# A change to a kernel

A Trainium2 kernel in raw Bass. Each change is traced through the code before it is run; then its result is given, and at the end why.

## The inputs

The reference program's inputs, by name, type and shape:

~~~text
x: float32 [128, 64, 1024]
itok_B_0_7: int32 [128]
itok_B_2182_4065: int32 [128]
itok_B_78_3631: int32 [128]
_lenS: int32 [128]
L0_cond_W_sess: float32 [8, 64, 128]
L0_cond_b_sess: float32 [8, 128]
L0_cond_W2: float32 [128, 64]
L0_cond_b2: float32 [64]
L1_cond_log_dt: float32 [64]
L1_cond_C: float32 [64, 64, 2]
L1_cond_log_A_real: float32 [64, 64]
L1_cond_A_imag: float32 [64, 64]
L1_cond_D: float32 [64]
~~~

## The kernel

This version passes the check below. Parts that the changes do not touch are left out, as marked.

~~~python
import math
from contextlib import ExitStack
import concourse.bass as bass
from concourse import mybir
ALU = mybir.AluOpType
ACT = mybir.ActivationFunctionType
AX_X = mybir.AxisListType.X
F32 = mybir.dt.float32
F16 = mybir.dt.float16
I32 = mybir.dt.int32
P = 128
SCALE = 256.0
UNSCALE = 1.0 / (SCALE * SCALE)
MAGIC = 12582912.0
TWO_PI_PARTS = (6.28125, 0.0019353071795864769)
LN2_PARTS = (0.693359375, -2.12194440054691e-04)
PI_BELOW = 3.1415925
LOWEST = -87.0
TWICE_SIN_HALF = (1.0176144365843791e-08, -3.095157979216937e-06, 0.0005208156304236139, -0.04166664486098041,
                  0.999999995696675)
COS_HALF = (-2.543995175047166e-10, 9.671914653951473e-08, -2.1700562699592253e-05, 0.0026041647592272,
            -0.12499999838779512, 0.9999999997790227)
# ... lines 23 to 39 left out
):
    B, H, T = x.shape
    S, _, HID = W_sess.shape
    N = A_imag.shape[1]
    assert B == P and HID == P and 2 * H == P and 2 * N == P
    HALF = T // 2
    PAIRS = B // 2
    NB = T // P
    CHUNK = 256
    CHUNKS = T // CHUNK
    PER = CHUNK // P
    TA = TB = 16
    BASES = (1, 4, 16, 64, 256)
    assert TA * TB == CHUNK and HALF == 512 and CHUNKS == 4 and PER == 2
    KROW = CHUNK + P
    S_SCALE = 16.0
    C_SCALE = SCALE * SCALE / S_SCALE
    x1_dram = nc.dram_tensor("x1_scratch", (H, B, T), F32).ap()
    k_dram = nc.dram_tensor("k_bounce", (H, CHUNK), F32).ap()
    k_scratch = nc.dram_tensor("k_halves", (2, H, KROW), F16)
    halves_dram = k_scratch.ap()
    NX = 8
    NW = 12
    XS = 12
    XO = XS - NX
    NS = 4
    NT = 4
    KG = 4
    HG = H // KG
    AHEAD = 3
    with ExitStack() as ctx:
        def sb(name, shape, dt):
            return ctx.enter_context(nc.sbuf_tensor(name, shape, dt))
        def sem(name):
            return ctx.enter_context(nc.semaphore(name))
        psum = ctx.enter_context(nc.psum_tensor("psum", [P, 8, HALF], F32))
# ... lines 76 to 98 left out
        zeros16 = sb("zeros16", [H, P], F16)
# ... lines 100 to 111 left out
        pow_c = sb("pow_c", [P, 4, 4, H], F32)
        pow_s = sb("pow_s", [P, 4, 4, H], F32)
# ... lines 114 to 118 left out
        outer = sb("outer", [P, H, TA], F32)
# ... lines 120 to 133 left out
        xt = sb("xt", [P, XS, T], F32)
# ... lines 135 to 162 left out
        s_bias = sem("s_bias")
# ... lines 164 to 173 left out
        s_parC = sem("s_parC")
# ... lines 175 to 190 left out
        o_ready = sem("o_ready")
        x1_ready = sem("x1_ready")
        t_loaded = [sem(f"t_loaded{n}") for n in range(NT)]
        c_loaded = [sem(f"c_loaded{n}") for n in range(NX)]
        out_stored = [sem(f"out_stored{n}") for n in range(NX)]
        c_last = sem("c_last")
        turned = sem("turned")
        u_hi_done = sem("u_hi_done")
# ... lines 199 to 207 left out
        in_split = sem("in_split")
        out_hi_done = sem("out_hi_done")
        out_split = sem("out_split")
        turn_made = sem("turn_made")
        state_made = sem("state_made")
        state_hi_done = sem("state_hi_done")
        state_split = sem("state_split")
        act_passed = sem("act_passed")
        pool_passed = sem("pool_passed")
        dve_passed = sem("dve_passed")
        tmp_done = sem("tmp_done")
        def hid_banks(s, j):
            at = 2 * (s % 2) if j == 0 else 4
            return psum[:, at:at + 2, :]
        mlp_banks = psum[:, 6:8, :]
        def flat(banks):
            return banks.rearrange("p a n -> p (a n)")
        def turn_bank(q):
            return psum[:, q, :]
        def y_bank(h, half):
            return psum[:, 2 + 2 * (h % 2) + half, :]
        def state_bank(c):
            at = 0 if c < 2 else B
            return psum[:, 6 if c == 0 else 7, at:at + B]
        in_bank = psum[:, 6, 0:CHUNK]
        mask = iota_t[:]
        small_col = {}
        def sm(name):
            if name not in small_col:
                small_col[name] = len(small_col)
            return small[:, small_col[name], :]
        kpsum = psum[:, 6, 0:HG * TB].rearrange("p (h b) -> p h b", b=TB)
        TRIG_PAIR = 8
        K_PAIR = 48
        SPLIT_PAIR = 56
        TOEP_PAIR = 59
        SHARE_PAIR = 40
        CSTEPS = H // NX
        EARLY = 2
        def parts_of(h):
            return 5 if h == 0 else 6 if h < EARLY else 2 if h < PARTED else 1
        PARTED = 5
        def by_dve(p):
            return p >= SHARE_PAIR and p % 2 == 1
        def act_halves(p):
            return p + 1 if p < SHARE_PAIR else SHARE_PAIR + (p - SHARE_PAIR) // 2 + 1
        def dve_halves(p):
            return (p - SHARE_PAIR) // 2 + 1
        def stored(p):
            return x1_stored[p % XS], 32 * (p // XS + 1)
        def load_rows(queue, h, begin, end):
            queue.dma_start(xt[begin:end, XO + h, :], x1_dram[h, begin:end, :]).then_inc(c_loaded[h], 16)
        block = ctx.enter_context(nc.Block())
        @block.sync
        def _(sp):
            for n, src in enumerate((channel_counts, session_ids, seq_lens)):
                sp.dma_start(ids_i[:, n, :], src.rearrange("(a b) -> a b", a=1)).then_inc(s_ids, 16)
            def load_x(p):
                sp.dma_start(xt[:, p % XS, :], x[2 * p:2 * p + 2].rearrange("b c t -> (b c) t")).then_inc(x_loaded[p % XS], 16)
            def store_x1(p):
                for j in range(2):
                    sp.dma_start(x1_dram[:, 2 * p + j:2 * p + j + 1, :].rearrange("c b t -> (c b) t"),
                                 xt[j * H:(j + 1) * H, p % XS, :]).then_inc(x1_stored[p % XS], 16)
            w_flat = w_tab[:].rearrange("p s h d -> p (s h d)")
            def offsets(at, n):
                _, values = nc.values_load_multi_w_load_instructions(
                    w_offset[0:1, 1, at:at + n], engines=[mybir.EngineType.SP],
                    min_val=0, max_val=(S - 1) * 2 * HID,
                    skip_runtime_bounds_check_because="w_offset is clamped to the table where it is made")
                return values
            def load_w(p, at):
                sp.dma_start(w_second[H:P, p % NW, :, :].rearrange("p h d -> p (h d)"),
                             w_flat[:, bass.ds(at, 2 * HID)]).then_inc(w_loaded[p % NW], 16)
            def stage1():
                for p in range(PAIRS):
                    if p % NX == 1 and p + NW - 1 < PAIRS:
                        at = offsets(p + NW - 1, min(NX, PAIRS - (p + NW - 1)))
                    if p == TRIG_PAIR:
                        store_zeros()
                    if p == K_PAIR + 2:
                        store_turned()
                    if p == K_PAIR + 4:
                        load_turned()
                    sp.wait_ge(x1_ready, 2 * p + 2)
                    if PAIRS - 4 <= p < PAIRS - 2:
                        for h in range(EARLY):
                            copy_rows(h, p)
                    store_x1(p)
                    q = p + XS - 2
                    if p >= 2 and q < PAIRS:
                        sp.wait_ge(*stored(q - XS))
                        load_x(q)
                    if p >= 1 and p + NW - 1 < PAIRS:
                        load_w(p + NW - 1, at[(p - 1) % NX])
                    if p == SPLIT_PAIR + 1:
                        store_kernel()
                    if TOEP_PAIR <= p < TOEP_PAIR + 2:
                        if p == TOEP_PAIR:
                            sp.wait_ge(s_kstored, 64)
                        load_toeplitz(p - TOEP_PAIR, p - TOEP_PAIR)
                    if p == PAIRS - 3:
                        for n in range(PAIRS - NX, PAIRS - 4):
                            sp.wait_ge(*stored(n))
                        for h in range(EARLY):
                            load_rows(sp, h, 2 * (PAIRS - NX), 2 * (PAIRS - 4))
                    if p == PAIRS - 1:
                        for h in range(EARLY + 1, PARTED):
                            load_rows(sp, h, 0, 2 * (PAIRS - NX))
            def store_turned():
                sp.wait_ge(s_kraw, 1)
                for g in range(KG):
                    sp.dma_start(k_dram[g * HG:(g + 1) * HG].rearrange("h (a b) -> a h b", b=TB),
                                 k_raw[g * 32:g * 32 + TA]).then_inc(s_kbounce, 16)
            def load_turned():
                sp.wait_ge(s_kbounce, 16 * KG)
                sp.dma_start(k_rows[:], k_dram).then_inc(s_krow, 16)
            def store_kernel():
                sp.wait_ge(s_ksplit, 1)
                for half, src in enumerate((k_hi, k_lo)):
                    sp.dma_start(halves_dram[half, :, 0:CHUNK], src[:]).then_inc(s_kstored, 16)
            def store_zeros():
                sp.wait_ge(s_zeros, 1)
                for half in range(2):
                    sp.dma_start(halves_dram[half, :, CHUNK:KROW], zeros16[:]).then_inc(s_kstored, 16)
            def load_toeplitz(h, slot):
                row = halves_dram[:, bass.ds(h, 1), :]
                sp.dma_start(toep[:, slot % NT, :, :], bass.AP(k_scratch, row.offset, [[1, P], [H * KROW, 2], [1, CHUNK]])
                             ).then_inc(t_loaded[slot % NT], 16)
            def copy_rows(h, p):
                sp.dma_start(xt[2 * p:2 * p + 2, XO + h, :], xt[h:H + h + 1:H, p % XS, :]).then_inc(c_loaded[h], 16)
            load_x(0)
            for ap, src in ((par[:, 0:N], log_A_real), (par[:, N:2 * N], A_imag),
                            (par[:, 2 * N:4 * N], C.rearrange("h n z -> h (n z)")), (ex[:, 0, :], log_dt.partition_broadcast(P))):
                sp.dma_start(ap, src).then_inc(s_par, 16)
            load_x(1)
            sp.wait_ge(s_offset, 1)
            at = offsets(0, NX)
            load_x(2)
            sp.dma_start(w2_sb[:], W2).then_inc(s_small, 16)
            sp.wait_ge(s_wsplit, 1)
            load_w(0, at[0])
            for j in range(2):
                sp.dma_start(b2_col[j * H:(j + 1) * H, :], b2.rearrange("(s a) -> s a", a=1)).then_inc(s_small, 16)
            load_w(1, at[1])
            sp.dma_start(d_col[:], D.rearrange("(s a) -> s a", a=1)).then_inc(s_small, 16)
            load_w(2, at[2])
            for p in range(3, NX):
                load_x(p)
                load_w(p, at[p])
            sp.dma_start(len_i[:], conv_lens.rearrange("(b a) -> b a", a=1)).then_inc(s_lens, 16)
            at = offsets(NX, NW - NX)
            for p in range(NX, NW):
                load_x(p)
                load_w(p, at[p - NX])
            stage1()
            def load_channel(h, slot):
                sp.dma_start(xt[:, XO + slot, :], x1_dram[bass.ds(h, 1)].rearrange("a b t -> (a b) t")).then_inc(c_loaded[slot], 16)
            def store_out(h, slot):
                sp.dma_start(out[:, bass.ds(h, 1), :].rearrange("b a t -> (b a) t"), xt[:, XO + slot, :]).then_inc(out_stored[slot], 16)
            def stage2_step(i, first, last):
                for s in range(NX):
                    h = i * NX + s
                    if last and s == NX - 1:
                        for half in range(2):
                            sp.wait_ge(out_ready, 2 * h + 1 + half)
                            cols = slice(half * HALF, (half + 1) * HALF)
                            sp.dma_start(out[:, h, cols], xt[:, XO + s, cols]).then_inc(out_stored[s], 16)
                    else:
                        sp.wait_ge(out_ready, 2 * h + 2)
                        store_out(h, s)
                    if not (last and s > 0) and not (first and s == 0):
                        nxt = (s + NX - 1) % NX
                        sp.wait_ge(out_stored[nxt], 16 * (i + (1 if s > 0 else 0)))
                        load_channel(h + NX - 1, nxt)
                    if not (last and s + NT >= NX):
                        load_toeplitz(h + NT, s)
            for p in range(PAIRS - 4, PAIRS):
                sp.wait_ge(*stored(p))
            for h in range(EARLY, PARTED):
                load_rows(sp, h, 2 * (PAIRS - NX), 2 * PAIRS)
            for h in range(PARTED, NX):
                load_channel(h, h)
                if h - PARTED < NT - 2:
                    load_toeplitz(h - PARTED + 2, h - PARTED + 2)
            stage2_step(0, True, False)
            with sp.Fori(1, CSTEPS - 1) as i:
                stage2_step(i, False, False)
            stage2_step(CSTEPS - 1, False, True)
            for s in range(NX):
                sp.wait_ge(out_stored[s], 16 * (CSTEPS + (1 if s == NX - 1 else 0)))
        @block.gpsimd
        def _(pool):
            nc.gpsimd.iota(iota_t[:], pattern=[[1, T]], base=0, channel_multiplier=0,
                           allow_small_or_imprecise_dtypes=True).then_inc(s_iota, 1)
            for n, base in enumerate(BASES):
                nc.gpsimd.memset(times[:, n:n + 1], float(base)).then_inc(s_iota, 1)
            nc.gpsimd.iota(part_index[:], pattern=[[0, 1]], base=0, channel_multiplier=1,
                           allow_small_or_imprecise_dtypes=True).then_inc(s_iota, 1)
            nc.gpsimd.memset(ident[:], 0.0).then_inc(s_ident0, 1)
            pool.wait_ge(s_ident0, 1)
            nc.gpsimd.affine_select(out=ident[:], in_=ident[:], compare_op=ALU.not_equal, fill=1.0, base=0,
                                    pattern=[[-1, P]], channel_multiplier=1).then_inc(s_ident, 1)
            done = [0]
            def link(ins):
                done[0] += 1
                ins.then_inc(s_pool, 1)
                pool.wait_ge(s_pool, done[0])
            mul = lambda o, a, b: nc.gpsimd.tensor_tensor(o, a, b, ALU.mult)
            add = lambda o, a, b: nc.gpsimd.tensor_tensor(o, a, b, ALU.add)
            sub = lambda o, a, b: nc.gpsimd.tensor_tensor(o, a, b, ALU.subtract)
            line = lambda o, a, m, c: nc.gpsimd.tensor_scalar(o, a, m, c, ALU.mult, ALU.add)
            shifted = lambda o, a, c, m: nc.gpsimd.tensor_scalar(o, a, c, m, ALU.add, ALU.mult)
            scaled = lambda o, a, m: nc.gpsimd.tensor_scalar(o, a, m, 1.0, ALU.mult, ALU.mult)
            pool.wait_ge(s_parC, 1)
            pool.wait_ge(s_par, 64)
            link(scaled(ex[:, 1, :], parT[:, 0, :], 1.0))
# ... lines 424 to 446 left out
            def over_times(v):
                return (v.unsqueeze(1).to_broadcast([P, 5, H]), times[:].unsqueeze(2).to_broadcast([P, 5, H]))
# ... lines 449 to 456 left out
            def polynomial(o, a, factors):
                link(line(o, a, factors[0], factors[1]))
                for c in factors[2:]:
                    link(mul(o, o, a))
                    link(shifted(o, o, c, 1.0))
# ... lines 462 to 470 left out
            for part in LN2_PARTS:
                link(scaled(turns, tab_k[:], -part))
                link(add(tab_re[:], tab_re[:], turns))
            polynomial(turns, tab_re[:], [1.0 / math.factorial(n) for n in range(7, -1, -1)])
            link(shifted(tab_re[:].bitcast(I32), tab_k[:], 127.0, float(1 << 23)))
            link(mul(tab_re[:], turns, tab_re[:]))
            scaled(ident2[:], ident[:, 0:N], 1.0)
            nc.gpsimd.memset(pow_c[:, :, 3, :], 1.0)
            link(nc.gpsimd.memset(pow_s[:, :, 3, :], 0.0))
            link(add(ident2[:], ident2[:], ident[:, N:P]))
            scaled(sm("sin"), tab_im[:, 0, :], 1.0)
            link(mul(tab_c[:], tab_c[:], tab_c[:]))
            link(scaled(sm("sin2"), tab_c[:, 0, :], 0.25))
            mul(tab_im[:], tab_im[:], tab_re[:])
            link(line(tab_c[:], tab_c[:], -0.5, 1.0))
            link(mul(tab_c[:], tab_c[:], tab_re[:]))
            one_c, one_s = tab_c[:, 0:4, :], tab_im[:, 0:4, :]
            scaled(pow_c[:, :, 2, :], one_c, 1.0)
            link(scaled(pow_s[:, :, 2, :], one_s, 1.0))
            for k in (1, 0):
                less_c, less_s = pow_c[:, :, k + 1, :], pow_s[:, :, k + 1, :]
                mul(pow_c[:, :, k, :], less_c, one_c)
                mul(pow_t[:], less_s, one_s)
                link(mul(pow_s[:, :, k, :], less_s, one_c))
                link(sub(pow_c[:, :, k, :], pow_c[:, :, k, :], pow_t[:]))
                link(mul(pow_t[:], less_c, one_s))
                link(add(pow_s[:, :, k, :], pow_s[:, :, k, :], pow_t[:]))
            def spread(dst_c, dst_s, base):
                shape = [P, H // 4, 4, 4]
                quarters = [slice(q * (H // 4), (q + 1) * (H // 4)) for q in range(4)]
                by_low = lambda t, hs: t[:, base, :, hs].rearrange("p k h -> p h k").unsqueeze(2).to_broadcast(shape)
                by_high = lambda t, hs: t[:, base + 1, :, hs].rearrange("p k h -> p h k").unsqueeze(3).to_broadcast(shape)
                split = lambda t, hs: t[:, hs].rearrange("p h (x y) -> p h x y", y=4)
                for a, b, dst, join in ((pow_c, pow_s, dst_c, sub), (pow_s, pow_c, dst_s, add)):
                    for hs in quarters:
                        mul(split(dst, hs), by_low(a, hs), by_high(pow_c, hs))
                        ins = mul(split(outer, hs), by_low(b, hs), by_high(pow_s, hs))
                    link(ins)
                    for hs in quarters:
                        ins = join(dst[:, hs], dst[:, hs], outer[:, hs])
                    link(ins)
            def in_quarters(op, *operands):
                for q in range(4):
                    ins = op(*(v[:, q * (H // 4):(q + 1) * (H // 4)] for v in operands))
                return ins
            def by_halves(dst, top, bottom, sign):
                link(in_quarters(lambda o, a: scaled(o, a, 1.0), dst[0:N], top[0:N]))
                link(in_quarters(lambda o, a: scaled(o, a, sign), dst[N:P], bottom[N:P]))
            spread(near_c[:, :, 1:], near_s[:, :, 1:], 0)
            scaled(near_c[:, :, 0], tab_c[:, 2, :], 1.0)
            link(scaled(near_s[:, :, 0], tab_im[:, 2, :], 1.0))
            by_halves(emat[:], near_c[:, :, 1:], near_s[:, :, 1:], 1.0)
            spread(far_c[:], far_s[:], 2)
# ... lines 524 to 529 left out
            sub(sm("er"), sm("er"), sm("sin2"))
            link(scaled(sm("ei"), sm("ei"), 0.5))
            scaled(sm("inv"), sm("inv"), 4.0)
            mul(sm("zr"), sm("er"), sm("a_re"))
            mul(sm("zr2"), sm("ei"), a_im)
# ... lines 535 to 585 left out
            def make_tables(i, s, first):
# ... lines 587 to 589 left out
                def near(t):
                    row = t[:, bass.ds(h, 1), 0:TB]
                    return bass.AP(row.tensor, row.offset, [row.ap[0], [1, 2], [0, TA], [1, TB]])
# ... lines 593 to 611 left out
                mul(turn_tab[:, at].rearrange("p f (k n) -> p (f k) n", n=N),
                    turn_hl[:, bass.ds(h, 1)].rearrange("p a f k -> p (a f k)").unsqueeze(2).to_broadcast([P, 4, N]),
                    ident2[:].unsqueeze(1).to_broadcast([P, 4, N])).then_inc(turn_made, 1)
                pool.wait_ge(gen_made, h + 1)
                pool.sem_inc(pool_passed, 1)
                scaled(out_tab[:, at, 0, :], gen[:, at, 0, :], C_SCALE).then_inc(out_hi_done, 1)
            for s in range(NX):
                make_tables(0, s, True)
# ... lines 620 to 623 left out
        def _(act):
            act.dma_start(ws_raw[:], W_sess.rearrange("s c d -> c s d")).then_inc(s_wraw, 16)
            act.dma_start(bs_sb[:], b_sess).then_inc(s_bs, 16)
            def split_hi(p):
                act.wait_ge(x_loaded[p % XS], 16 * (p // XS + 1))
                if p >= NS:
                    act.wait_ge(h_ready, p - NS + 1)
                act.sem_inc(act_passed, 1)
                nc.scalar.activation(xs[:, p % NS, 0, :], xt[:, p % XS, :], ACT.Copy,
                                     scale=channel_scale[:, p:p + 1]).then_inc(hi_by_act, 1)
            def evacuate_kernel():
                act.wait_ge(s_kmm, 1)
                nc.scalar.activation(k_raw[:], kpsum, ACT.Copy).then_inc(s_kraw, 1)
            def stage1(begin, end):
                for p in range(begin, end):
                    act.wait_ge(h_ready, p + 1)
                    if p >= 2:
                        act.wait_ge(o_ready, 2 * p - 2)
                    for j in (1, 0):
                        act.sem_inc(act_passed, 1)
                        nc.scalar.activation(hid[:, p % 2, j, :], flat(hid_banks(p, j)), ACT.Gelu,
                                             bias=bias_all[:, 2 * p + j:2 * p + j + 1],
                                             scale=UNSCALE).then_inc(gelu_done, 1)
                        if p == K_PAIR and j == 1:
                            evacuate_kernel()
                    if p + AHEAD < PAIRS and not by_dve(p + AHEAD):
                        split_hi(p + AHEAD)
                    if p == PAIRS - 4:
                        for n in range(PAIRS - XS, PAIRS - NX):
                            act.wait_ge(*stored(n))
                    if PAIRS - 4 <= p < PAIRS - 4 + EARLY + 1:
                        load_rows(act, p - (PAIRS - 4), 0, 2 * (PAIRS - NX))
            def copy_last_rows():
                for p in (PAIRS - 2, PAIRS - 1):
                    act.wait_ge(x1_ready, 2 * p + 2)
                    for h in range(EARLY):
                        done = c_last if h == 0 and p == PAIRS - 1 else c_loaded[h]
                        act.dma_start(xt[2 * p:2 * p + 2, XO + h, :], xt[h:H + h + 1:H, p % XS, :]).then_inc(done, 16)
            act.wait_ge(s_zeros, 1)
            nc.scalar.activation(warm[:], zeros16[:, 0:1], ACT.Gelu)
            act.wait_ge(s_wraw, 16)
            nc.scalar.activation(w_tab[:, :, 0, :], ws_raw[:], ACT.Copy, scale=SCALE).then_inc(s_whi, 1)
            act.wait_ge(s_scale, 1)
            for p in range(AHEAD):
                split_hi(p)
            act.wait_ge(s_bias, 1)
            stage1(0, TRIG_PAIR)
            act.wait_ge(s_re, 1)
            nc.scalar.activation(sm("t_step"), sm("re"), ACT.Tanh, scale=0.5).then_inc(s_trig, 1)
            stage1(TRIG_PAIR, PAIRS)
            copy_last_rows()
            def split_u(i, s, q):
                h = i * NX + s
                act.wait_ge(turned, 2 * h + q + 1)
                act.sem_inc(act_passed, 1)
                nc.scalar.activation(u_hi[:, s % 2, q * (NB // 2):(q + 1) * (NB // 2), :].rearrange("p k b -> p (k b)"),
                                     turn_bank(q), ACT.Copy, scale=SCALE).then_inc(u_hi_done, 1)
            def split_in(i, s):
                h = i * NX + s
                act.wait_ge(gen_turned, h + 1)
                nc.scalar.activation(in_tab[:, s % 2, 0].rearrange("p k m -> p (k m)"), in_bank, ACT.Copy,
                                     scale=SCALE).then_inc(in_hi_done, 1)
            def split_state(h, s, c):
                act.wait_ge(state_made, 3 * h + c + 1)
                nc.scalar.activation(state[:, s % 2, c, 0, :], state_bank(c), ACT.Copy,
                                     scale=S_SCALE * UNSCALE).then_inc(state_hi_done, 1)
            def unscale(h, s, half):
                act.wait_ge(conv_done, 2 * h + 2 - half)
                nc.scalar.activation(y_bank(s, half), y_bank(s, half), ACT.Copy, scale=UNSCALE).then_inc(y_scaled, 1)
            def step2(i, first, last):
# ... lines 694 to 718 left out
        def _(dve):
            chain = [0]
            def link(ins):
                chain[0] += 1
                ins.then_inc(s_chain, 1)
                dve.wait_ge(s_chain, chain[0])
            V = nc.vector
            V.memset(zeros16[:], 0.0).then_inc(s_zeros, 1)
            V.memset(ones_row[:], 1.0).then_inc(s_ones, 1)
            dve.wait_ge(s_iota, 7)
# ... lines 729 to 750 left out
            def spread_parameters():
                dve.wait_ge(s_par, 64)
                c_parts = par[:, 2 * N:4 * N].rearrange("h (n z) -> h n z", z=2)
                for k, v in enumerate((par[:, 0:N], par[:, N:2 * N], c_parts[:, :, 0], c_parts[:, :, 1])):
                    ins = V.tensor_copy(par2[:, k], v.unsqueeze(1).to_broadcast([H, 2, N]))
                ins.then_inc(s_par2, 1)
            def take_parameters():
                dve.wait_ge(s_parT, 1)
                V.tensor_copy(parT[:], psum[:, 6, 0:4 * H].rearrange("p (k h) -> p k h", k=4)).then_inc(s_parC, 1)
            def find_shortest():
                link(V.tensor_reduce(seq_min[:, 0:1], ids_f[:, 2, :], AX_X, ALU.min))
                link(V.tensor_copy(seq_min_i[:], seq_min[:, 0:1]))
            def reciprocals():
                dve.wait_ge(s_abs2, 1)
                dve.wait_ge(s_trig, 1)
                link(V.tensor_scalar(sm("one_minus_t"), sm("t_step"), -1.0, 1.0, ALU.mult, ALU.add))
                V.reciprocal(sm("inv"), sm("abs2"))
                V.reciprocal(sm("inv_t"), sm("one_minus_t")).then_inc(s_inv, 1)
            def split_hi(p):
                dve.wait_ge(h_ready, p - NS + 1)
                dve.wait_ge(x_loaded[p % XS], 16 * (p // XS + 1))
                dve.sem_inc(dve_passed, 1)
                V.tensor_scalar(xs[:, p % NS, 0, :], xt[:, p % XS, :], channel_scale[:, p:p + 1], None,
                                ALU.mult).then_inc(hi_by_dve, 1)
            def split_lo(p):
                if by_dve(p):
                    dve.wait_ge(hi_by_dve, dve_halves(p))
                else:
                    dve.wait_ge(hi_by_act, act_halves(p))
                V.scalar_tensor_tensor(out=xs[:, p % NS, 1, :], in0=xt[:, p % XS, :],
                                       scalar=channel_scale[:, p:p + 1], in1=xs[:, p % NS, 0, :],
                                       op0=ALU.mult, op1=ALU.subtract).then_inc(x_split, 1)
            def add_mlp(p, masked):
                s = p % XS
                if not masked:
                    for half in range(2):
                        cols = slice(half * HALF, (half + 1) * HALF)
                        dve.wait_ge(o_ready, 2 * p + half + 1)
                        V.scalar_tensor_tensor(out=xt[:, s, cols], in0=mlp_banks[:, half, :], scalar=b2_col[:, 0:1],
                                               in1=xt[:, s, cols], op0=ALU.add, op1=ALU.add).then_inc(x1_ready, 1)
                    return
                dve.wait_ge(o_ready, 2 * p + 2)
                if p > 0:
                    dve.wait_ge(x1_ready, 2 * p)
                dve.sem_inc(dve_passed, 1)
                V.tensor_scalar(tmp[:], flat(mlp_banks), b2_col[:, 0:1], None, ALU.add).then_inc(tmp_done, 1)
                dve.wait_ge(tmp_done, 2 * p + 1)
                V.scalar_tensor_tensor(out=tmp[:], in0=iota_t[:], scalar=seq_pair[:, p:p + 1],
                                       in1=tmp[:], op0=ALU.is_lt, op1=ALU.mult).then_inc(tmp_done, 1)
                dve.wait_ge(tmp_done, 2 * p + 2)
                V.tensor_tensor(xt[:, s, :], xt[:, s, :], tmp[:], ALU.add).then_inc(x1_ready, 2)
            def stage1(masked):
                for p in range(PAIRS):
                    if p == TRIG_PAIR:
                        reciprocals()
                    if p + AHEAD < PAIRS:
                        if by_dve(p + AHEAD):
                            split_hi(p + AHEAD)
                        split_lo(p + AHEAD)
                    add_mlp(p, masked)
            def split_u(i, s, q):
                h = i * NX + s
                blocks = slice(q * (NB // 2), (q + 1) * (NB // 2))
                dve.wait_ge(u_hi_done, 2 * h + q + 1)
                V.scalar_tensor_tensor(out=u_lo[:, s % 2, blocks, :].rearrange("p k b -> p (k b)"),
                                       in0=turn_bank(q), scalar=SCALE,
                                       in1=u_hi[:, s % 2, blocks, :].rearrange("p k b -> p (k b)"),
                                       op0=ALU.mult, op1=ALU.subtract).then_inc(u_split, 1)
            def split_in(i, s):
                h = i * NX + s
                dve.wait_ge(in_hi_done, h + 1)
                V.scalar_tensor_tensor(out=in_tab[:, s % 2, 1].rearrange("p k m -> p (k m)"), in0=in_bank, scalar=SCALE,
                                       in1=in_tab[:, s % 2, 0].rearrange("p k m -> p (k m)"),
                                       op0=ALU.mult, op1=ALU.subtract).then_inc(in_split, 1)
            def split_out(i, s):
                h = i * NX + s
                dve.wait_ge(out_hi_done, h + 1)
                dve.sem_inc(dve_passed, 1)
                V.scalar_tensor_tensor(out=out_tab[:, s % 2, 1, :], in0=gen[:, s % 2, 0, :], scalar=C_SCALE,
                                       in1=out_tab[:, s % 2, 0, :], op0=ALU.mult, op1=ALU.subtract).then_inc(out_split, 1)
            def split_state(h, s, c):
                dve.wait_ge(state_hi_done, 3 * h + c + 1)
                V.scalar_tensor_tensor(out=state[:, s % 2, c, 1, :], in0=state_bank(c), scalar=S_SCALE * UNSCALE,
                                       in1=state[:, s % 2, c, 0, :], op0=ALU.mult, op1=ALU.subtract).then_inc(state_split, 1)
            def finish(h, s, half):
                dve.wait_ge(y_scaled, 2 * h + 2 - half)
                dve.sem_inc(dve_passed, 1)
                y = y_bank(s, half)
                backwards = bass.AP(y.tensor, y.offset + HALF - 1, [y.ap[0], [-1, HALF]])
                cols = slice((1 - half) * HALF, (2 - half) * HALF)
                V.copy_predicated(xt[:, XO + s % NX, cols], mask[:, cols].bitcast(I32), backwards).then_inc(out_ready, 1)
            def step2(i, first, last):
                for s in range(NX):
# ... lines 844 to 849 left out
                    if first and s == 1:
                        dve.wait_ge(c_last, 16)
                    if begun:
                        finish(h - 1, s - 1, 1)
# ... lines 854 to 861 left out
            def stage2():
                dve.wait_ge(s_lens, 16)
                link(V.tensor_copy(len_f[:], len_i[:]))
                dve.wait_ge(x1_ready, 2 * PAIRS)
                split_u(0, 0, 0)
                split_in(0, 0)
# ... lines 868 to 871 left out
                with dve.Fori(1, CSTEPS - 1) as i:
                    step2(i, False, False)
                step2(CSTEPS - 1, False, True)
                for half in (1, 0):
                    finish(H - 1, NX - 1, half)
            spread_parameters()
            split_lo(0)
            dve.wait_ge(s_biasmm, 1)
            V.tensor_copy(bias_all[:], psum[:, 7, 0:B]).then_inc(s_bias, 1)
            take_parameters()
            find_shortest()
# ... lines 883 to 887 left out
            shortest = dve.value_load(seq_min_i[0:1, 0:1])
            before = chain[0]
            with dve.If(shortest >= T):
                stage1(False)
                stage2()
            chain[0] = before
            with dve.Else():
                stage1(True)
                stage2()
        @block.tensor
        def _(pe):
            M = nc.tensor.matmul
            def keep_busy(n):
                for _ in range(n):
                    M(psum[:, 0, 0:P], zeros16[:], zeros16[:], start=True, stop=True)
            pe.wait_ge(s_zeros, 1)
            keep_busy(8)
            pe.wait_ge(s_ones, 1)
            pe.wait_ge(s_idsf, 1)
            M(psum[:, 3, 0:3 * B], ones_row[:], ids_f[:].rearrange("a n b -> a (n b)"), start=True, stop=True).then_inc(s_idsmm, 1)
            keep_busy(16)
            pe.wait_ge(s_bs, 16)
            pe.wait_ge(s_onehot, 1)
            M(psum[:, 7, 0:B], bs_sb[:], onehot[:], start=True, stop=True).then_inc(s_biasmm, 1)
            def turn_parameters():
                pe.wait_ge(s_par2, 1)
                pe.wait_ge(s_ident, 1)
                for k in range(4):
                    ins = nc.tensor.transpose(psum[:, 6, k * H:(k + 1) * H], par2[:, k].rearrange("h a n -> h (a n)"),
                                              ident[0:H, 0:H])
                ins.then_inc(s_parT, 1)
            w_flat = w_tab[:].rearrange("p s h d -> p (s h d)")
            def offsets(i):
                _, values = nc.values_load_multi_w_load_instructions(
                    w_offset[0:1, 0, bass.ds(i * NX, NX)], engines=[mybir.EngineType.PE],
                    min_val=0, max_val=(S - 1) * 2 * HID,
                    skip_runtime_bounds_check_because="w_offset is clamped to the table where it is made")
                return values
            def hidden(p, at):
                pe.wait_ge(w_loaded[p % NW], 16 * (p // NW + 1))
                pe.wait_ge(x_split, p + 1)
                if p > 0:
                    pe.wait_ge(gelu_done, 2 * p - 1)
                for bank in range(2):
                    cols = slice(bank * HALF, (bank + 1) * HALF)
                    for n, (weight, half) in enumerate(((0, 0), (0, 1), (1, 0))):
                        M(hid_banks(p, 0)[:, bank, :], w_flat[:, bass.ds(at + weight * HID, HID)],
                          xs[0:H, p % NS, half, cols], start=n == 0, stop=n == 2)
                        ins = M(hid_banks(p, 1)[:, bank, :], w_second[H:P, p % NW, weight, :],
                                xs[H:P, p % NS, half, cols], start=n == 0, stop=n == 2)
                ins.then_inc(h_ready, 1)
            def output(p):
                pe.wait_ge(gelu_done, 2 * p + 2)
                for bank in range(2):
                    if p > 0:
                        pe.wait_ge(x1_ready, 2 * p - 1 + bank)
                    for j in range(2):
                        ins = M(mlp_banks[j * H:(j + 1) * H, bank, :], w2_sb[:],
                                hid[:, p % 2, j, bank * HALF:(bank + 1) * HALF], start=True, stop=True)
                    ins.then_inc(o_ready, 1)
            def kernel_products():
                pe.wait_ge(s_gmat, 1)
                pe.wait_ge(x1_ready, 2 * K_PAIR - 2)
                for n in range(HG):
                    for g in range(KG):
                        h = g * HG + n
                        ins = M(kpsum[g * 32:g * 32 + TA, n, :], far_u[:, h, 0, :], emat[:, h, :], start=True, stop=True)
                ins.then_inc(s_kmm, 1)
            def stage1():
                for p in range(PAIRS):
                    if p % NX == 0:
                        at = offsets(p // NX)
                    hidden(p, at[p % NX])
                    if p == 1:
                        pe.wait_ge(s_small, 64)
                        pe.wait_ge(s_parC, 1)
                    if p == K_PAIR:
                        kernel_products()
                        pe.wait_ge(s_kraw, 1)
                    if p > 0:
                        output(p - 1)
                output(PAIRS - 1)
            turn_parameters()
            keep_busy(16)
            pe.wait_ge(s_offset, 1)
            pe.wait_ge(s_wsplit, 1)
            stage1()
            def turn(i, s, q, first):
                h = i * NX + s
                if q == 0:
                    pe.wait_ge(c_loaded[s], 16 * (i + parts_of(s)))
                if not (first and s == 0):
                    pe.wait_ge(u_split, 2 * h - 1 + q)
                for b in range(NB // 2):
                    k = q * (NB // 2) + b
                    ins = nc.tensor.transpose(turn_bank(q)[:, b * P:(b + 1) * P], xt[:, XO + s, k * P:(k + 1) * P], ident[:])
                ins.then_inc(turned, 1)
            def turn_first(q):
                rows = 2 * (PAIRS - 1)
                if q == 0:
                    pe.wait_ge(c_loaded[0], 16 * parts_of(0))
                for b in range(NB // 2):
                    k = q * (NB // 2) + b
                    block = slice(k * P, (k + 1) * P)
                    nc.tensor.transpose(turn_bank(q)[:, b * P:b * P + rows], xt[0:rows, XO, block], ident[0:rows, 0:rows])
                    ins = M(turn_bank(q)[:, b * P + rows:(b + 1) * P], xt[:, (PAIRS - 1) % XS, block], ident[:, 0:H + 1:H],
                            start=True, stop=True)
                ins.then_inc(turned, 1)
            def turn_gen(i, s):
                h = i * NX + s
                pe.wait_ge(gen_made, h + 1)
                for b in range(PER):
                    ins = nc.tensor.transpose(in_bank[:, b * P:(b + 1) * P], gen[:, s % 2, 1, b * P:(b + 1) * P], ident[:])
                ins.then_inc(gen_turned, 1)
            TERMS = ((0, 0), (0, 1), (1, 0))
# ... lines 1003 to 1023 left out
            def chunk_of_y(s, c):
                at = CHUNK * (1 - c % 2)
                return y_bank(s, 1 - c // 2)[:, at:at + CHUNK]
            def own(i, s, first):
                h = i * NX + s
                pe.wait_ge(t_loaded[s % NT], 16 * (i * (NX // NT) + s // NT + 1))
                if not (first and s < 2):
                    pe.wait_ge(out_ready, 2 * h - 2)
                for c in range(CHUNKS):
                    y = chunk_of_y(s, c)
                    for b in range(PER):
                        for n, (half, u) in enumerate(TERMS):
                            M(y[:, 0:CHUNK - b * P], u_halves[u][:, s % 2, PER * c + b, :], toep[:, s % NT, half, b * P:CHUNK],
                              start=c % 2 == 0 and b == 0 and n == 0, stop=False)
            def carried(h, s, c):
                if c == 1:
                    pe.wait_ge(out_split, h + 1)
                pe.wait_ge(state_split, 3 * h + c)
                for n, (half, u) in enumerate(TERMS):
                    ins = M(chunk_of_y(s, c), state[:, s % 2, c - 1, u, :], out_tab[:, s % 2, half, :],
                            start=False, stop=c % 2 == 1 and n == 2)
                if c % 2 == 1:
                    ins.then_inc(conv_done, 1)
            def step2(i, first, last):
                for s in range(NX):
# ... lines 1049 to 1061 left out
                    own(i, s, first)
            pe.wait_ge(x1_ready, 2 * PAIRS - 1)
            turn_first(0)
            turn_gen(0, 0)
            pe.wait_ge(x1_ready, 2 * PAIRS)
            turn_first(1)
            step2(0, True, False)
# ... lines 1069 to 1073 left out
_INS = ['x', 'itok_B_0_7', 'itok_B_2182_4065', 'itok_B_78_3631', '_lenS', 'L0_cond_W_sess', 'L0_cond_b_sess',
        'L0_cond_W2', 'L0_cond_b2', 'L1_cond_log_dt', 'L1_cond_C', 'L1_cond_log_A_real', 'L1_cond_A_imag', 'L1_cond_D']
_OUTS = [((128, 64, 1024), 'float32')]
def kernel(**inputs):
# ... lines 1078 to 1083 left out
    for name in _INS:
        a = _np.ascontiguousarray(inputs[name])
        arrays[f"in_{name}_dram"] = a
        args.append(nc.dram_tensor(f"in_{name}_dram", a.shape, _mybir.dt.from_np(a.dtype), kind="ExternalInput").ap())
    for i, (shape, dtype) in enumerate(_OUTS):
        dt = _mybir.dt.from_np(_np.dtype(dtype))
        args.append(nc.dram_tensor(f"out_{i}_dram", shape, dt, kind="ExternalOutput").ap())
# ... lines 1091 to 1095 left out
~~~

## The check

Each version is built for the chip and then run in the instruction-level simulator with its race detector on. The run must end, and the outputs must be finite and agree with the reference within bounds. A version can fail by a data race, a semaphore race, a deadlock, NaN or inf, wrong values, a read of memory that it has not written, or a refusal by the build. The simulator fills memory that was never written with NaN and refuses most reads of bytes that still belong to an earlier tile. The race detector takes semaphore waits and drains, with what follows from them, as order. Queue order serves between TensorE's matmuls and transposes, except in the row-tile case below; on another engine it does not order a compute instruction's write after an earlier compute instruction's read, whatever the distance. It also counts as data races, when nothing orders them, two engines on one PSUM bank and 32-partition quadrant, reads included; two matmuls from different row tiles of one tiling mode into one bank and quadrant; and two Pool instructions in which different Q7 cores both read or both write the same 16 partitions, the cores being counted from each operand's start partition. A wait on an engine's compute instruction covers its earlier compute instructions. Most reads of SBUF or PSUM bytes last written under another tensor's name are refused, padding included.

## Change 1, to the kernel above

~~~diff
--- before.py
+++ after.py
@@ -217,9 +217,9 @@
         dve_passed = sem("dve_passed")
         tmp_done = sem("tmp_done")
         def hid_banks(s, j):
-            at = 2 * (s % 2) if j == 0 else 4
+            at = 2 * (s % 2) if j == 0 else 4 if s == 0 else 6
             return psum[:, at:at + 2, :]
-        mlp_banks = psum[:, 6:8, :]
+        mlp_banks = psum[:, 4:6, :]
         def flat(banks):
             return banks.rearrange("p a n -> p (a n)")
         def turn_bank(q):
@@ -236,17 +236,17 @@
             if name not in small_col:
                 small_col[name] = len(small_col)
             return small[:, small_col[name], :]
-        kpsum = psum[:, 6, 0:HG * TB].rearrange("p (h b) -> p h b", b=TB)
+        kpsum = psum[:, 4, 0:HG * TB].rearrange("p (h b) -> p h b", b=TB)
         TRIG_PAIR = 8
-        K_PAIR = 48
-        SPLIT_PAIR = 56
-        TOEP_PAIR = 59
+        K_PAIR = 49
+        SPLIT_PAIR = 54
+        TOEP_PAIR = 58
         SHARE_PAIR = 40
         CSTEPS = H // NX
         EARLY = 2
         def parts_of(h):
-            return 5 if h == 0 else 6 if h < EARLY else 2 if h < PARTED else 1
-        PARTED = 5
+            return NX if h == 0 else NX + 1 if h < EARLY else 2 if h < PARTED else 1
+        PARTED = 4
         def by_dve(p):
             return p >= SHARE_PAIR and p % 2 == 1
         def act_halves(p):
@@ -255,6 +255,9 @@
             return (p - SHARE_PAIR) // 2 + 1
         def stored(p):
             return x1_stored[p % XS], 32 * (p // XS + 1)
+        def copy_rows(queue, h, p):
+            done = c_last if h == 0 and p == PAIRS - 1 else c_loaded[h]
+            queue.dma_start(xt[2 * p:2 * p + 2, XO + h, :], xt[h:H + h + 1:H, p % XS, :]).then_inc(done, 16)
         def load_rows(queue, h, begin, end):
             queue.dma_start(xt[begin:end, XO + h, :], x1_dram[h, begin:end, :]).then_inc(c_loaded[h], 16)
         block = ctx.enter_context(nc.Block())
@@ -284,15 +287,20 @@
                         at = offsets(p + NW - 1, min(NX, PAIRS - (p + NW - 1)))
                     if p == TRIG_PAIR:
                         store_zeros()
+                    if p == K_PAIR:
+                        store_turned()
                     if p == K_PAIR + 2:
-                        store_turned()
-                    if p == K_PAIR + 4:
                         load_turned()
                     sp.wait_ge(x1_ready, 2 * p + 2)
-                    if PAIRS - 4 <= p < PAIRS - 2:
+                    if PAIRS - NX + 2 <= p < PAIRS - 4:
                         for h in range(EARLY):
-                            copy_rows(h, p)
+                            copy_rows(sp, h, p)
                     store_x1(p)
+                    if p == PAIRS - NX + 1:
+                        for h in range(EARLY):
+                            sp.wait_ge(*stored(PAIRS - XS + h))
+                            for n in (p - 1, p):
+                                copy_rows(sp, h, n)
                     q = p + XS - 2
                     if p >= 2 and q < PAIRS:
                         sp.wait_ge(*stored(q - XS))
@@ -305,11 +313,6 @@
                         if p == TOEP_PAIR:
                             sp.wait_ge(s_kstored, 64)
                         load_toeplitz(p - TOEP_PAIR, p - TOEP_PAIR)
-                    if p == PAIRS - 3:
-                        for n in range(PAIRS - NX, PAIRS - 4):
-                            sp.wait_ge(*stored(n))
-                        for h in range(EARLY):
-                            load_rows(sp, h, 2 * (PAIRS - NX), 2 * (PAIRS - 4))
                     if p == PAIRS - 1:
                         for h in range(EARLY + 1, PARTED):
                             load_rows(sp, h, 0, 2 * (PAIRS - NX))
@@ -333,8 +336,6 @@
                 row = halves_dram[:, bass.ds(h, 1), :]
                 sp.dma_start(toep[:, slot % NT, :, :], bass.AP(k_scratch, row.offset, [[1, P], [H * KROW, 2], [1, CHUNK]])
                              ).then_inc(t_loaded[slot % NT], 16)
-            def copy_rows(h, p):
-                sp.dma_start(xt[2 * p:2 * p + 2, XO + h, :], xt[h:H + h + 1:H, p % XS, :]).then_inc(c_loaded[h], 16)
             load_x(0)
             for ap, src in ((par[:, 0:N], log_A_real), (par[:, N:2 * N], A_imag),
                             (par[:, 2 * N:4 * N], C.rearrange("h n z -> h (n z)")), (ex[:, 0, :], log_dt.partition_broadcast(P))):
@@ -385,6 +386,8 @@
                 sp.wait_ge(*stored(p))
             for h in range(EARLY, PARTED):
                 load_rows(sp, h, 2 * (PAIRS - NX), 2 * PAIRS)
+            for n in range(EARLY):
+                sp.wait_ge(c_loaded[n], 16 * parts_of(n))
             for h in range(PARTED, NX):
                 load_channel(h, h)
                 if h - PARTED < NT - 2:
@@ -496,18 +499,22 @@
                 link(mul(pow_t[:], less_c, one_s))
                 link(add(pow_s[:, :, k, :], pow_s[:, :, k, :], pow_t[:]))
             def spread(dst_c, dst_s, base):
-                shape = [P, H // 4, 4, 4]
-                quarters = [slice(q * (H // 4), (q + 1) * (H // 4)) for q in range(4)]
-                by_low = lambda t, hs: t[:, base, :, hs].rearrange("p k h -> p h k").unsqueeze(2).to_broadcast(shape)
-                by_high = lambda t, hs: t[:, base + 1, :, hs].rearrange("p k h -> p h k").unsqueeze(3).to_broadcast(shape)
-                split = lambda t, hs: t[:, hs].rearrange("p h (x y) -> p h x y", y=4)
+                shape = [P, H // 2, 3, 3]
+                halves = [slice(q * (H // 2), (q + 1) * (H // 2)) for q in range(2)]
+                by_low = lambda t, hs: t[:, base, 0:3, hs].rearrange("p k h -> p h k").unsqueeze(2).to_broadcast(shape)
+                by_high = lambda t, hs: t[:, base + 1, 0:3, hs].rearrange("p k h -> p h k").unsqueeze(3).to_broadcast(shape)
+                square = lambda t, hs: t[:, hs].rearrange("p h (x y) -> p h x y", y=4)
+                inner = lambda t, hs: square(t, hs)[:, :, 0:3, 0:3]
+                every = slice(0, H)
                 for a, b, dst, join in ((pow_c, pow_s, dst_c, sub), (pow_s, pow_c, dst_s, add)):
-                    for hs in quarters:
-                        mul(split(dst, hs), by_low(a, hs), by_high(pow_c, hs))
-                        ins = mul(split(outer, hs), by_low(b, hs), by_high(pow_s, hs))
+                    for hs in halves:
+                        mul(inner(dst, hs), by_low(a, hs), by_high(pow_c, hs))
+                        ins = mul(inner(outer, hs), by_low(b, hs), by_high(pow_s, hs))
                     link(ins)
-                    for hs in quarters:
-                        ins = join(dst[:, hs], dst[:, hs], outer[:, hs])
+                    scaled(square(dst, every)[:, :, 3, :], a[:, base].rearrange("p k h -> p h k"), 1.0)
+                    scaled(square(dst, every)[:, :, 0:3, 3], a[:, base + 1, 0:3].rearrange("p k h -> p h k"), 1.0)
+                    for hs in halves:
+                        ins = join(inner(dst, hs), inner(dst, hs), inner(outer, hs))
                     link(ins)
             def in_quarters(op, *operands):
                 for q in range(4):
@@ -651,14 +658,20 @@
                     if p == PAIRS - 4:
                         for n in range(PAIRS - XS, PAIRS - NX):
                             act.wait_ge(*stored(n))
-                    if PAIRS - 4 <= p < PAIRS - 4 + EARLY + 1:
+                    if PAIRS - 4 <= p < PAIRS - 4 + EARLY:
                         load_rows(act, p - (PAIRS - 4), 0, 2 * (PAIRS - NX))
+                    if p == PAIRS - 2:
+                        for h in range(EARLY):
+                            copy_rows(act, h, PAIRS - 4)
             def copy_last_rows():
-                for p in (PAIRS - 2, PAIRS - 1):
-                    act.wait_ge(x1_ready, 2 * p + 2)
-                    for h in range(EARLY):
-                        done = c_last if h == 0 and p == PAIRS - 1 else c_loaded[h]
-                        act.dma_start(xt[2 * p:2 * p + 2, XO + h, :], xt[h:H + h + 1:H, p % XS, :]).then_inc(done, 16)
+                for h in range(EARLY):
+                    for p in (PAIRS - 3, PAIRS - 2):
+                        act.wait_ge(x1_ready, 2 * p + 2)
+                        copy_rows(act, h, p)
+                load_rows(act, EARLY, 0, 2 * (PAIRS - NX))
+                act.wait_ge(x1_ready, 2 * PAIRS)
+                for h in range(EARLY):
+                    copy_rows(act, h, PAIRS - 1)
             act.wait_ge(s_zeros, 1)
             nc.scalar.activation(warm[:], zeros16[:, 0:1], ACT.Gelu)
             act.wait_ge(s_wraw, 16)
@@ -897,9 +910,9 @@
         @block.tensor
         def _(pe):
             M = nc.tensor.matmul
-            def keep_busy(n):
+            def keep_busy(n, bank=0):
                 for _ in range(n):
-                    M(psum[:, 0, 0:P], zeros16[:], zeros16[:], start=True, stop=True)
+                    M(psum[:, bank, 0:P], zeros16[:], zeros16[:], start=True, stop=True)
             pe.wait_ge(s_zeros, 1)
             keep_busy(8)
             pe.wait_ge(s_ones, 1)
@@ -926,7 +939,7 @@
             def hidden(p, at):
                 pe.wait_ge(w_loaded[p % NW], 16 * (p // NW + 1))
                 pe.wait_ge(x_split, p + 1)
-                if p > 0:
+                if p > 1:
                     pe.wait_ge(gelu_done, 2 * p - 1)
                 for bank in range(2):
                     cols = slice(bank * HALF, (bank + 1) * HALF)
@@ -957,10 +970,12 @@
                 for p in range(PAIRS):
                     if p % NX == 0:
                         at = offsets(p // NX)
+                    if p == 1:
+                        pe.wait_ge(s_parC, 1)
+                        pe.wait_ge(s_bias, 1)
                     hidden(p, at[p % NX])
                     if p == 1:
                         pe.wait_ge(s_small, 64)
-                        pe.wait_ge(s_parC, 1)
                     if p == K_PAIR:
                         kernel_products()
                         pe.wait_ge(s_kraw, 1)
~~~

### Trace

1. The diff in order.
- `hid_banks`: j=1 moves to banks 4-5 for pair 0 and to banks 6-7 for every later pair. `mlp_banks` and `kpsum` move to bank 4 onwards.
- Constants: `K_PAIR` 49, `SPLIT_PAIR` 54, `TOEP_PAIR` 58, `PARTED` 4. `parts_of` gives 8, 9, 2, 2, 1, 1, 1, 1.
- `copy_rows` becomes shared by queues. Pair 63 of channel 0 goes to `c_last`.
- SP: `store_turned` at pair 49, `load_turned` at 51, copies of pairs 56-57 at 57, and of 58 and 59 at their own pair. The reload of rows 112-119 from DRAM is removed with its waits.
- SP tail: new waits on `c_loaded[0]` and `c_loaded[1]`.
- Pool `spread`: 3x3 products, with the edges copied.
- ACT: load of channel 2 moved, copy of pair 60 at p=62, and copies of 61-63 in `copy_last_rows`.
- PE: `keep_busy` takes a bank, hidden(1) loses its gelu wait, and the waits on `s_parC` and `s_bias` come before hidden(1).

2. Hidden banks. hidden(0) writes banks 0-1 and 4-5, so parameters in bank 6 and biases in bank 7 stay. hidden(1) writes 2-3 and 6-7, after `s_parC` and `s_bias`, whose instructions read banks 6 and 7. Does hidden(1) need a gelu? gelu(0) reads 0-1 and 4-5, which are disjoint. hidden(2) waits for `gelu_done` 3: gelu(0, j=0) is 2 and gelu(1, j=1) is 3, so banks 0-1 and 6-7 are free. hidden(63) waits for 125, which is gelu(62, j=1). Closed.

3. Output banks 4-5. output(0) waits for `gelu_done` 2, after both gelus of pair 0. output(p) waits for `x1_ready` 2p-1 and 2p, the adds of pair p-1. These close the reuse.

4. `kpsum` in bank 4. At PE p=49, `kernel_products` waits for `x1_ready` 96, that is pairs 0..47, and output(47) was the last writer of the bank. output(48) follows the `s_kraw` wait. ACT evacuates after gelu(49, j=1), which needs h_ready 50 and o_ready 96, both available before the products. SP has passed x1_ready 98 when it reaches `store_turned` at p=49, and that implies `s_kraw`. There is no cycle. Any user of `SPLIT_PAIR` other than `store_kernel` would be in left-out lines and is not judged.

5. `spread`. Index 3 of pow_c is 1 and of pow_s is 0. Position (3, y) is low[y] and (x, 3) is high[x], for cosine and sine alike. The added `scaled` calls write elements outside `inner`, and the last `link` waits on an instruction after them. Corners of `outer` are not written, and `inner(outer, hs)` does not read them. Each operand has a partition dim plus at most three free dims. Closed.

6. Counts. Channel 0 gets one ACT load of rows 0-111 plus copies of pairs 56..62, which is 8, with pair 63 on `c_last`. Channel 1 gets 1 + 8 = 9. Channel 2 gets the ACT load and SP rows 112-127, which is 2. Channel 3 gets the SP load at p=63 and the SP tail, again 2. Channels 4..7 get one `load_channel` each. All equal `parts_of`. `load_toeplitz` for 2 and 3 goes with h=4 and 5.

7. Destinations. Channel 0 lies in slot 4 (pair 52) and channel 1 in slot 5 (pair 53). SP waits `stored(52)` and `stored(53)` before its first copies. Channel 3 is slot 7 (pair 55): SP loads it at p=63 after x1_ready 128, which follows from gelu_done 128, and ACT had waited for stored(52..55) at p=60. Rows 0-111 need stores 0..51 as well: store 55 was issued after SP waited for stored(51) at p=53. Closed.

8. Sources. Pairs 56..59 are in slots 8..11, which `load_channel(4..7)` overwrites. The new tail waits `c_loaded[0]` >= 128 and `c_loaded[1]` >= 144 cover every copy from them, and `stored(p)` was waited for pairs 60..63; for 56..59 the `x1_dram` stores also read these slots. Is stored(56..59) still waited anywhere after the removed block? Of the last twelve pairs, SP waits only for 52, 53 and 60..63 by the printed lines, and ACT for 52..55. Each pair has its own `x1_stored` entry. So `load_rows(sp, 2..3, 112, 128)` reads DRAM rows of pairs 56..59 and `load_channel(4)` overwrites slot 8, with no wait for those stores. The Trainium skill's DMA page says two DMAs on one queue are not ordered and that completion is not FIFO. The removed lines `for n in range(PAIRS - NX, PAIRS - 4): sp.wait_ge(*stored(n))` were what held this.

9. Is there an indirect order for those stores? x1_ready, gelu_done and the copies' increments come from other instructions. The loads of x stop at pair 63, whose wait was for stored(51). The tail loop is `for p in range(PAIRS - 4, PAIRS)`, so it begins at 60. None of the printed waits names entries 8..11 at value 32*5 = 160. The finding stands: a read after write in `x1_dram` with nothing ordering it.

10. Readiness of each copied pair. SP copies 56-57 after x1_ready 116, and 58 and 59 after 118 and 120. ACT copies 61 and 62 after waiting 124 and 126, and 63 after 128. Pair 60 is copied at `if p == PAIRS - 2:` in ACT's stage1 with no x1 wait. What does ACT know at p=62? It waited h_ready 63 and o_ready 122. output(60), which brings o_ready to 122, waited for x1_ready 119 and 120, so pair 59. hidden(62) is issued before output(61), and its x_split 63 comes from DVE step 59. ACT therefore knows x1_ready 120, whereas add_mlp(60) brings it to 122.

11. Both masked and unmasked `add_mlp` write all of slot 0 for pair 60, after `o_ready`. The copy reads partitions h and 64+h of slot 0. ACT has no split at p=62, since 62 + 3 exceeds 63. Nothing orders the DVE write against this DMA read. In time the add probably lands first, so values may well be right, but the detector goes by order.

12. Stage 2 banks. `turn_gen` writes bank 6 after output(63) waited gelu_done 128. Banks 4-5 are written by `own` of channel 1 after x1_ready 128. Both close.

13. Forecast. The copy of pair 60 on the ACT queue is unordered with the DVE add in every schedule and is met first. The lost waits for stores 56..59 give a second unordered pair soon after. Both are data races, and no earlier deadlock or build fault appears in the printed lines.

Verdict before the run: it fails with a data race (chance of passing: 5 in 100).

### Result

The version failed with a data race.

~~~text
RaceCondition: Single-core race (core 0)
READ(xt) without proper synchronization with prior op WRITE(xt) which is DVE instruction #223, but this READ is only synchronized with DVE instructions through #220. The current op is SDMA packets on HWDGE queue of Activation (qActDynamicHW) engines 0,1 (#4 on engine 0).
Prior Instruction I-3641 : DVE TensorScalarPtr wait:S[o_ready]>=121 out=[dt.float32@xt_set:[[12288, 128], [1, 512]]] in=[dt.float32@psum_set+2048:[[4096, 128], [1, 512]], dt.float32@b2_col_set:[[1, 128], [1, 1]], dt.float32@xt_set:[[12288, 128], [1, 512]]] op0=AluOpType.add reverse0=False op1=AluOpType.add reverse1=False apply_transpose=False is_tensor_scalar_addr=False is_scalar_tensor_tensor=True is_tensor_tensor_scan=False negate_second_output=False  update:S[x1_ready]++1
Current Instruction I-2567 : ACT DMACopy out=[dt.float32@xt_set+1478656:[[12288, 2], [1, 1024]]] in=[dt.float32@xt_set:[[786432, 2], [1, 1024]]] queue=qActDynamicHW mode=Copy oob_is_err=True cce_op=AluOpType.bypass single_packet=False ant_dge_precooked=False  update:S[c_loaded0]+=16
~~~

## Trying a fix

Steps 10 and 11 found it: I-2567 is ACT's channel 0 copy of pair 60, I-3641 (#223) DVE's first-half add; ordering reaches #220. ACT must wait for `x1_ready` 122 there. Step 8's lost waits for stores 56..59 need restoring before SP's tail loads.

~~~diff
--- before.py
+++ after.py
@@ -383,5 +383,5 @@
                     if not (last and s + NT >= NX):
                         load_toeplitz(h + NT, s)
-            for p in range(PAIRS - 4, PAIRS):
+            for p in range(PAIRS - NX, PAIRS):
                 sp.wait_ge(*stored(p))
             for h in range(EARLY, PARTED):
@@ -662,4 +662,5 @@
                         load_rows(act, p - (PAIRS - 4), 0, 2 * (PAIRS - NX))
                     if p == PAIRS - 2:
+                        act.wait_ge(x1_ready, 2 * (PAIRS - 4) + 2)
                         for h in range(EARLY):
                             copy_rows(act, h, PAIRS - 4)
~~~

The wait for 122 covers both halves of `add_mlp(60)`. It cannot block: `output(60)` needs only pair 60's gelus, which ACT issued earlier. The tail now waits for 160 on entries 8..11 and 192 on entries 0..3, the exact totals of their stores, before the DRAM reads and the overwrites of slots 8..11. The remaining risk lies in stage 2 and in any left-out users of the moved banks and `SPLIT_PAIR`. Chance of passing: 85 in 100.

The patched version passed the check.

The pass confirms the two hunks together; on a chip the patched version was not run. The second cures and holds ACT's queue until 122. The first repeats order that is already there, and this run does not show that it is needed: "need restoring" is false, since `stored(60)` covers stores 56..59. "`output(60)` needs only pair 60's gelus" is false too: PE also waits for `x1_ready` 119 and 120, behind hidden(61). SP could copy pair 60 after its own wait.

## Why change 1 failed

A DMA read needs a wait, on the queue that issues it, that covers another engine's write of its source. The race message and the code give this rule. The Trainium skill's DMA page adds that the issuing sequencer does such waiting before dispatch. Before the change SP made this copy after `sp.wait_ge(x1_ready, 2 * p + 2)`. A chip has no other order here either, so it could copy rows without the MLP term; how often is not run.

The trace in hindsight. Steps 10 and 11 decided it, and they hold.

Steps 8 and 9 are false: "with no wait for those stores" and "with nothing ordering it". SP waits for the stores of pairs 60..63. Each store spans 64 rows, so k = 16, as for pairs 56..59 earlier on the same queue. The DMA page says each engine's increment lands after all its earlier writes, so a full count for pair 60 covers them. A finished write has also finished reading its slot.

Step 8's "were what held this" is also false: the removed waits guarded the removed load at p = 61, and the tail's waits cover the later accesses without them.

Step 13 repeats this as "a second unordered pair". The patched version restores waits for those stores, so its pass does not test the point; the argument rests on the code and the page.

Two smaller slips changed nothing. Step 1 says that j=1 "moves to banks 4-5 for pair 0", but it was in banks 4-5 before the change. Step 8's "Each pair has its own `x1_stored` entry" holds only among twelve pairs in a row, since the entry is `p % XS`.

Step 4 left any other `SPLIT_PAIR` user open; the patched version's result settles it for the simulator.

To carry over. When a copy moves to another engine's queue, check that the new issuer's waits, with what follows from them, cover the write that makes its source, and work out which pair they really reach. Before calling a removed completion wait a fault, check whether a later full count on the same queue and the same 16 DMA engines covers the earlier stores.
